# A change to a kernel

A Trainium2 kernel in raw Bass. Each change is traced through the code before it is run; then its result is given, and at the end why.

## The inputs

From the reference program:

~~~python
kernel_name = 'mk_flamingo_gated_d1_seqx_r8_84c938'
~~~

The reference program's inputs, by name, type and shape:

~~~text
x: float32 [32, 128, 128]
ctx_1024: float32 [32, 128, 128]
g_xattn: float32 [1]
g_ffn: float32 [1]
L0_xattn_W_qkv: float32 [128, 384]
L0_xattn_b_qkv: float32 [384]
L0_xattn_W_out: float32 [128, 128]
L0_xattn_b_out: float32 [128]
L0_ffn_Wg: float32 [128, 8]
L0_ffn_W1: float32 [8, 128, 512]
L0_ffn_b1: float32 [8, 512]
L0_ffn_W2: float32 [8, 512, 128]
L0_ffn_b2: float32 [8, 128]
~~~

## The kernel

This version passes the check below. Parts that the changes do not touch are left out, as marked.

~~~python
import struct
from contextlib import ExitStack
import concourse.bass as bass
from concourse import mybir
F32 = mybir.dt.float32
BF16 = mybir.dt.bfloat16
U32 = mybir.dt.uint32
ALU = mybir.AluOpType
ACT = mybir.ActivationFunctionType
AX = mybir.AxisListType
P = 128
GB = 4
EPS = 1e-5
Q_PARTS = (0, 0, 0, 1, 1, 2)
K_PARTS = (0, 1, 2, 0, 1, 0)
REC = 2 * P + 2
ONES_B = struct.unpack("<f", struct.pack("<I", 0x3F803F80))[0]
def flamingo_kernel(nc, x, ctx_in, g_xattn, g_ffn, w_qkv, b_qkv, w_out, b_out, wg, w1, b1, w2, b2, consts, out):
    B, L, D = x.shape
    E, _, F = w1.shape
    T = B * L
    CAP = -(-T // E)
    HEADS = 16
    HD = D // HEADS
    HV = 32
    SCALE = float(HD) ** -0.5
    NG = B // GB
    GT = GB * L
    SLOTS = len(Q_PARTS)
    HALF = P // 2
    HH = HEADS // 2
    KR = HALF - 2
    FC = F // P
    ET = CAP // P
    NONE = 2 * T
    FIRST, LAST = -8, 4 * (NG - 1) + 11
    assert L == P and D == P and CAP == 4 * P and F == 4 * P and E == 8
    with ExitStack() as ctx:
        def sb(name, shape, dt=F32):
            return ctx.enter_context(nc.sbuf_tensor(name, shape, dt))
        def ps(name, banks=2):
            return ctx.enter_context(nc.psum_tensor(name, [P, banks, 512], F32))
        def sem(name):
            return ctx.enter_context(nc.semaphore(name))
        def sem2(name):
            return [sem(name + "0"), sem(name + "1")]
        rec_dram = nc.dram_tensor("rec_dram", (T, REC), F32).ap()
        S = ps("S")
        TS = ps("TS")
        O = ps("O", 1)
        M = ps("M", 1)
        X = ps("X")
        cst = sb("cst", [P, 2 * P + GB * E + B])
        ident = cst[:, 0:P]
        iota = cst[:, 2 * P:2 * P + GB * E].rearrange("p (k e) -> p k e", e=E)
        token_code = cst[:, 2 * P + GB * E:]
# ... lines 57 to 72 left out
        zeros = sb("zeros", [P, REC])
        fence_v = sb("fence_v", [P, 5])
        fence_p = sb("fence_p", [P, 1])
        x_sb = sb("x_sb", [P, B, D])
# ... lines 77 to 94 left out
        rl = sb("rl", [P, HEADS])
        on = [sb(f"on{i}", [P, D]) for i in range(2)]
        onT = [sb(f"onT{i}", [P, L]) for i in range(2)]
        st2 = sb("st2", [P, GB, 6])
        mv2 = sb("mv2", [P, GB, 2])
        rs2 = sb("rs2", [P, 2, GB])
        rec = [sb(f"rec{i}", [P, GB, REC]) for i in range(3)]
        xn2T = sb("xn2T", [P, GT])
        lgs = sb("lgs", [P, GB, E])
        lmax = sb("lmax", [P, GB])
        ldif = sb("ldif", [P, GB, E])
        lexp = sb("lexp", [P, GB, E])
        lsum = sb("lsum", [P, GB])
# ... lines 108 to 110 left out
        seen = sb("seen", [P, E], BF16)
        seen_g = sb("seen_g", [P, E])
        at_e = sb("at_e", [P, GB, E])
        loc = sb("loc", [P, GB])
        over = sb("over", [P, GB])
        base = sb("base", [P, GB])
        slot = [sb(f"slot{i}", [P, GB], U32) for i in range(3)]
        w1s = [sb(f"w1s{i}", [P, F]) for i in range(2)]
        w2s = [sb(f"w2s{i}", [P, FC, D]) for i in range(2)]
        b1_all = sb("b1_all", [P, E, FC])
        b2_all = sb("b2_all", [P, E, D])
        b1_act = [sb(f"b1_act{i}", [P, 1, FC]) for i in range(2)]
        b1_dve = [sb(f"b1_dve{i}", [P, 1, FC]) for i in range(2)]
# ... lines 124 to 128 left out
        yb = sb("yb", [P, CAP])
        gate2 = [sb(f"gate2_{i}", [P, ET]) for i in range(2)]
        tok = [sb(f"tok{i}", [P, ET], U32) for i in range(2)]
        fin = [sb(f"fin{i}", [P, ET, D]) for i in range(2)]
        s_cst, s_wqkv, s_bias, s_late = sem("s_cst"), sem("s_wqkv"), sem("s_bias"), sem("s_late")
        s_zero, s_vset, s_tanh, s_pset, s_gain = sem("s_zero"), sem("s_vset"), sem("s_tanh"), sem("s_pset"), sem("s_gain")
        x_in = [sem(f"x_in{i}") for i in range(4)]
        c_in, m_in = sem2("c_in"), sem2("m_in")
        q_in, k_in = [sem(f"q_in{i}") for i in range(3)], [sem(f"k_in{i}") for i in range(3)]
        x1_out = [sem(f"x1_out{i}") for i in range(3)]
        sent = [sem(f"sent{i}") for i in range(3)]
        p_cT, p_xT, p_q, p_k, p_v = sem("p_cT"), sem("p_xT"), sem("p_q"), sem("p_k"), sem("p_v")
        g_zero = sem("g_zero")
        g_vals, a_pad, v_pad, g_pad = sem("g_vals"), sem("a_pad"), sem("v_pad"), sem("g_pad")
        p_back, a_O = sem("p_back"), sem("a_O")
        p_S, p_m, p_T, p_O, p_oT, p_at = sem("p_S"), sem("p_m"), sem("p_T"), sem("p_O"), sem("p_oT"), sem("p_at")
        p_nT, p_lg, p_pos = sem("p_nT"), sem("p_lg"), sem("p_pos")
# ... lines 146 to 149 left out
        v_rl, v_on, v_x1, v_st2, v_mv2, g_xn2 = sem("v_rl"), sem("v_on"), sem("v_x1"), sem("v_st2"), sem("v_mv2"), sem("g_xn2")
        v_lg, v_ldif, v_route, v_mask, v_pos, v_place, v_slot = (sem("v_lg"), sem("v_ldif"), sem("v_route"), sem("v_mask"),
                                                                sem("v_pos"), sem("v_place"), sem("v_slot"))
        g_e1, g_rs1, g_e2, g_rs2, g_xb, q_split, k_split = (sem("g_e1"), sem("g_rs1"), sem("g_e2"), sem("g_rs2"), sem("g_xb"),
                                                           sem("q_split"), sem("k_split"))
# ... lines 155 to 161 left out
        x_v = x.rearrange("b p d -> p b d")
        out_v = out.rearrange("b p d -> p b d")
# ... lines 164 to 166 left out
        def is_batch(n):
            return 0 <= n < B
        def is_group(g):
            return 0 <= g < NG
        BATCH_TASKS = ("m", "at", "back", "oT")
        def x_tasks(c):
            j, g = c % GB, c // GB
            first = {1: ("v", g), 2: ("cT", g + 2), 3: ("k", g + 2)}.get(j)
            third = {2: ("lg", g - 2), 3: ("pos", g - 2)}.get(j)
            if g + 2 == 0:
                first, third = (first, ("k", 0)) if j == 2 else (None if j == 3 else first, third)
            second = {1: ("nT", g - 2), 2: ("xT", g + 2), 3: ("q", g + 2)}.get(j)
            bank0 = [("at", c - 5), second]
            bank1 = [first, third]
            bank2 = [("m", c - 1), ("back", c - 4), ("oT", c - 4)]
            ok = lambda t: t is not None and (is_batch(t[1]) if t[0] in BATCH_TASKS else is_group(t[1]))
            return [[t for t in bank if ok(t)] for bank in (bank0, bank1, bank2)]
        before = {}
# ... lines 185 to 195 left out
        o_out = O[:, 0, 0:2 * L]
        def bank_free(eng, name, idx):
            t = before[(name, idx)]
            if t is not None:
                eng.wait_ge(emptied[t[0]], t[1] + 1)
        def split(eng, ops, side, H):
            p = H % 2
            eng.wait_ge((a_q, a_k)[side], H + 1)
            if H >= 1:
                eng.wait_ge((q_split, k_split)[side], H)
            first = parts[side][p][:, 0, :]
            ops.tensor_tensor(rest[side][:], full[side][:], first, ALU.subtract)
            ops.tensor_tensor(parts[side][p][:, 1, :], full[side][:], first, ALU.subtract).then_inc((q_rest, k_rest)[side], 1)
            eng.wait_ge((q_rest, k_rest)[side], H + 1)
            ops.tensor_tensor(parts[side][p][:, 2, :], rest[side][:], parts[side][p][:, 1, :],
                              ALU.subtract).then_inc((q_split, k_split)[side], 1)
        ZEROED = 8
        def zeros_sent(p):
            return 16 * len(range(p, ZEROED, 3))
        def run_steps(step_fn):
            for c in range(FIRST, LAST + 1):
                step_fn(c)
        block = ctx.enter_context(nc.Block())
        @block.sync
        def _(sp):
            sp.dma_start(x_sb[:, 0:GB, :], x_v[:, 0:GB, :]).then_inc(x_in[0], 16)
            sp.dma_start(c_sb[0][:], ctx_v[:, 0:GB, :]).then_inc(c_in[0], 16)
            sp.dma_start(cst[:], consts).then_inc(s_cst, 16)
            sp.dma_start(wqkv[:], w_qkv).then_inc(s_wqkv, 16)
            for i in range(2):
                for a in range(2):
                    at = i * D + a * HALF
                    sp.dma_start(bqk[a * HALF:(a + 1) * HALF, i:i + 1],
                                 b_qkv[at:at + HALF].rearrange("(h d o) -> d h o", d=HD, o=1),
                                 allow_slow_non_contiguous=True).then_inc(s_bias, 16)
            sp.dma_start(gains[:, 0:1], g_xattn.rearrange("(a n) -> a n", a=1).broadcast_to([P, 1])).then_inc(s_gain, 16)
            sp.dma_start(gains[:, 1:2], g_ffn.rearrange("(a n) -> a n", a=1).broadcast_to([P, 1])).then_inc(s_gain, 16)
            def load_w1(e):
                sp.dma_start(w1s[e % 2][:], w1[e]).then_inc(w1_in[e % 2], 16)
            def load_w2(e):
                sp.dma_start(w2s[e % 2][:], w2[e].rearrange("(f p) n -> p f n", p=P)).then_inc(w2_in[e % 2], 16)
            def late_loads():
                sp.dma_start(x_sb[:, GB:2 * GB, :], x_v[:, GB:2 * GB, :]).then_inc(x_in[1], 16)
                sp.dma_start(bv[:], b_qkv[2 * D:3 * D].rearrange("(a n) -> a n", a=1).broadcast_to([P, D])).then_inc(s_late, 16)
                sp.dma_start(bout[:], b_out.rearrange("(a n) -> a n", a=1).broadcast_to([P, D])).then_inc(s_late, 16)
                sp.dma_start(wout[:], w_out).then_inc(s_late, 16)
                sp.dma_start(wg_sb[:], wg).then_inc(s_late, 16)
            pieces = ([("k", s) for part in range(3) for s in range(SLOTS) if K_PARTS[s] == part] +
                      [("q", s) for s in range(SLOTS)])
            def pack(H, lo, hi):
# ... lines 246 to 254 left out
                for i in range(lo, hi):
                    side, s = pieces[i]
                    part = (K_PARTS if side == "k" else Q_PARTS)[s]
                    if i % SLOTS == 0:
                        sp.wait_ge(a_k if side == "k" else a_q, H + 1)
                    elif part == 1:
                        sp.wait_ge(k_rest if side == "k" else q_rest, H + 1)
                    elif part == 2:
                        sp.wait_ge(k_split if side == "k" else q_split, H + 1)
                    dst = (kp if side == "k" else qp)[H % 3][s:P:HD, :, :]
                    src = parts[side == "k"][H % 2][:, part, :]
                    sp.dma_start(dst, src).then_inc((k_in if side == "k" else q_in)[H % 3], 16)
            def step(c):
                j, g = c % GB, c // GB
                loads, stores = j == 0 and is_group(g + 2), j == 0 and is_group(g - 2)
                if is_batch(c - 1):
                    n, p = c - 1, (c - 1) % 2
                    G = n // GB
# ... lines 273 to 279 left out
                            pack(0, 0, 2 * SLOTS)
                    elif j < 3:
                        pack(g + 1, 4 * j, 4 * j + 4)
                if stores:
                    sp.wait_ge(v_x1, GB * (g - 2) + GB)
                    sl = bass.ds((g - 2) * GB, GB)
                    sp.dma_start(out_v[:, sl, :], rec[(g - 2) % 3][:, :, D:2 * D]).then_inc(x1_out[(g - 2) % 3], 16)
                if loads and g + 2 >= 1:
                    if g + 2 >= 2:
                        sp.wait_ge(p_cT, g + 1)
                    sp.dma_start(c_sb[g % 2][:], ctx_v[:, bass.ds((g + 2) * GB, GB), :]).then_inc(c_in[g % 2], 16)
                if c == -8:
                    late_loads()
                if c == -2:
                    sp.dma_start(x_sb[:, 2 * GB:3 * GB, :], x_v[:, 2 * GB:3 * GB, :]).then_inc(x_in[2], 16)
                if c == 0:
                    sp.dma_start(x_sb[:, 3 * GB:, :], x_v[:, 3 * GB:, :]).then_inc(x_in[3], 16)
                if c == B + 2:
                    for e in range(2):
                        load_w1(e)
                        load_w2(e)
                    sp.dma_start(b1_all[:], b1.rearrange("e (f p) -> p e f", p=P),
                                 allow_slow_non_contiguous=True).then_inc(b12_in, 16)
                    sp.dma_start(b2_all[:], b2.rearrange("(a e) n -> a (e n)", a=1).broadcast_to([P, E * D])).then_inc(b12_in, 16)
            run_steps(step)
            def load_xe(e):
                sp.dma_start(xe[e % 2][:], rec_v[e][:, :, 0:D]).then_inc(xe_in[e % 2], 16)
            def load_xr(e):
                sp.dma_start(xr[e % 2][:], rec_v[e][:, :, D:REC]).then_inc(xr_in[e % 2], 16)
            for p in range(3):
                sp.wait_ge(sent[p], zeros_sent(p) + 16 * GB * len(range(p, NG, 3)))
            for e in range(2):
                load_xe(e)
            for e in range(2):
                load_xr(e)
            sp.wait_ge(p_eT, 1)
            load_xe(2)
# ... lines 317 to 320 left out
                    sp.wait_ge(p_eT, e)
                    load_xe(e + 1)
                sp.wait_ge(p_Y, e - 1)
                load_w2(e)
                sp.wait_ge(v_fin, e - 1)
                load_xr(e)
            for p in range(3):
                sp.wait_ge(x1_out[p], 16 * len(range(p, NG, 3)))
            for p in range(2):
                sp.wait_ge(fin_out[p], 16 * ET * (E // 2))
        @block.tensor
        def _(pe):
            def group_task(name, idx):
                bank_free(pe, name, idx)
                if name == "cT":
                    pe.wait_ge(c_in[idx % 2], 16 * (idx // 2) + 16)
                    if idx == 0:
                        pe.wait_ge(s_cst, 16)
# ... lines 339 to 341 left out
                elif name == "xT":
                    pe.wait_ge(a_xn, idx + 1)
                    for k in range(GB):
                        mm = nc.tensor.transpose(X[:, 0, k * L:(k + 1) * L], xn[:, k, :], ident)
                    mm.then_inc(p_xT, 1)
                elif name == "k":
                    pe.wait_ge(a_cT, idx + 1)
                    if idx == 0:
                        pe.wait_ge(s_vset, 1)
                    nc.tensor.matmul(X[:, 1, :], wk_dh[:], cT[idx % 2][:], start=True, stop=True).then_inc(p_k, 1)
                elif name == "q":
                    pe.wait_ge(a_xT, idx + 1)
                    nc.tensor.matmul(X[:, 0, :], wq_dh[:], xnT[:], start=True, stop=True).then_inc(p_q, 1)
                elif name == "v":
                    for k in range(GB):
                        mm = nc.tensor.matmul(X[:, 1, k * L:(k + 1) * L], cT[idx % 2][:, k * L:(k + 1) * L],
                                              wqkv[:, 2 * D:3 * D], start=True, stop=True)
                    mm.then_inc(p_v, 1)
                elif name == "nT":
                    pe.wait_ge(g_xn2, idx + 1)
                    for k in range(GB):
                        mm = nc.tensor.transpose(X[:, 0, k * L:(k + 1) * L], rec[idx % 3][:, k, 0:D], ident)
                    mm.then_inc(p_nT, 1)
                elif name == "lg":
                    pe.wait_ge(a_nT, idx + 1)
                    for k in range(GB):
                        mm = nc.tensor.matmul(X[:, 1, k * E:(k + 1) * E], xn2T[:, k * L:(k + 1) * L], wg_sb[:],
                                              start=True, stop=True)
                    mm.then_inc(p_lg, 1)
                elif name == "pos":
                    pe.wait_ge(v_mask, idx + 1)
                    for k in range(GB):
                        o = X[:, 1, k * E:(k + 1) * E]
# ... lines 375 to 420 left out
            def step(c):
# ... lines 422 to 431 left out
                if is_batch(c - 1):
                    bank_free(pe, "m", c - 1)
                    pe.wait_ge(v_red, 4 * c)
                    nc.tensor.transpose(m_out, negm[(c - 1) % 2][:], ident).then_inc(p_m, 1)
                for t in at_q[0]:
                    group_task(t[0], t[1])
                if is_batch(c - 5):
                    bank_free(pe, "at", c - 5)
                    pe.wait_ge(a_oT, c - 4)
                    nc.tensor.matmul(X[:, 0, 0:D], onT[(c - 5) % 2][:], wout_g[:], start=True, stop=True).then_inc(p_at, 1)
                if is_batch(c - 3):
                    values(c - 3, 0, 0)
# ... lines 444 to 468 left out
            def turn(e):
                pe.wait_ge(xe_in[e % 2], 16 * (e // 2) + 16)
                if e >= 2:
                    pe.wait_ge(a_eT, e - 1)
                for t in range(ET):
                    mm = nc.tensor.transpose(S[:, e % 2, t * P:(t + 1) * P], xe[e % 2][:, t, 0:D], ident)
                mm.then_inc(p_eT, 1)
            def hidden(e):
                pe.wait_ge(a_eT, e + 1)
                pe.wait_ge(w1_in[e % 2], 16 * (e // 2) + 16)
                for f in range(FC):
                    if e >= 1:
                        pe.wait_ge(a_H if f % 2 == 0 else v_H, 2 * (e - 1) + f // 2 + 1)
                    bank = (TS[:, 0, :], O[:, 0, :], TS[:, 1, :], M[:, 0, :])[f]
                    nc.tensor.matmul(bank, w1s[e % 2][:, f * P:(f + 1) * P], xeT[e % 2][:], start=True, stop=True).then_inc(p_H, 1)
            def outputs(e):
                pe.wait_ge(a_H, 2 * e + 2)
                pe.wait_ge(v_H, 2 * e + 2)
                pe.wait_ge(w2_in[e % 2], 16 * (e // 2) + 16)
                if e >= 2:
                    pe.wait_ge(v_yb, e - 1)
                for t in range(ET):
                    for f in range(FC):
                        mm = nc.tensor.matmul(X[:, e % 2, t * P:(t + 1) * P], hid[e % 2][:, f, t * P:(t + 1) * P],
                                              w2s[e % 2][:, f, :], start=(f == 0), stop=(f == FC - 1))
                mm.then_inc(p_Y, 1)
# ... lines 495 to 508 left out
        def _(act):
            def proj(side, H):
                act.wait_ge((p_q, p_k)[side], H + 1)
                if H >= 1:
                    act.wait_ge((q_split, k_split)[side], H)
                bias = bq_s[:, 0:1] if side == 0 else bqk[:, 1:2]
                nc.scalar.activation(full[side][:], X[:, side, :], ACT.Identity, bias=bias,
                                     scale=(SCALE, 1.0)[side]).then_inc((a_qf, a_kf)[side], 1)
            def first_part(side, H):
                act.wait_ge((a_qf, a_kf)[side], H + 1)
                if H >= 2:
                    act.wait_ge((q_in, k_in)[side][(H - 2) % 3], 16 * SLOTS * ((H - 2) // 3 + 1))
                nc.scalar.activation(parts[side][H % 2][:, 0, :], full[side][:], ACT.Copy).then_inc((a_q, a_k)[side], 1)
            def normed1(H, ks):
                if ks[0] == 0:
                    act.wait_ge(v_nm, H + 1)
                    if H >= 1:
                        act.wait_ge(p_xT, H)
                for k in ks:
                    row = x_sb[:, bass.ds(H * GB + k, 1), :].rearrange("p o d -> p (o d)")
                    mm = nc.scalar.activation(xn[:, k, :], row, ACT.Identity, bias=nm1[:, k:k + 1], scale=rs1[:, 1, k:k + 1])
                return mm
            def exps(n, u, a):
                if n >= 2 and u == 0 and a == 0:
                    act.wait_ge(p_O, n - 1)
                act.wait_ge(p_T, 2 * (2 * n + u) + a + 1)
                first = (2 * a + u) * 4 * L
                nc.scalar.activation(prob[n % 2][:, first:first + 4 * L], TS[:, a, :], ACT.Exp).then_inc(a_exp, 1)
            def step(c):
# ... lines 538 to 554 left out
                if j == (2 if g + 2 else 1) and is_group(g + 2):
                    H = g + 2
# ... lines 557 to 576 left out
                if j == 2 and is_group(g + 2):
                    H = g + 2
                    act.wait_ge(p_xT, H + 1)
                    if H >= 1:
                        act.wait_ge(p_q, H)
                    nc.scalar.activation(xnT[:], X[:, 0, :], ACT.Copy).then_inc(a_xT, 1)
                if j == 3 and is_group(g + 2):
                    proj(0, g + 2)
                if j == 1 and is_group(g - 2):
                    G = g - 2
                    act.wait_ge(p_nT, G + 1)
                    nc.scalar.activation(xn2T[:], X[:, 0, :], ACT.Copy).then_inc(a_nT, 1)
                if j == 3 and is_group(g + 2) and g + 2 != 0:
                    first_part(1, g + 2)
                if j == 3 and is_group(g + 2):
                    first_part(0, g + 2)
# ... lines 593 to 596 left out
                        act.wait_ge(p_at, n - 1)
                    nc.scalar.activation(onT[n % 2][:], oT_out, ACT.Copy).then_inc(a_oT, 1)
                if j == 1 and g + 2 == 0:
                    normed1(0, (0, 1, 2, 3)).then_inc(a_xn, 1)
                elif j == 1 and is_group(g + 2):
                    normed1(g + 2, (0, 1))
                if j == 2 and is_group(g - 2):
                    G = g - 2
                    act.wait_ge(v_ldif, G + 1)
                    nc.scalar.activation(lexp[:], ldif[:], ACT.Exp).then_inc(a_lexp, 1)
            nc.scalar.memzero(qp[0][:]).then_inc(a_pad, 1)
            run_steps(step)
            def expert(e):
                p = e % 2
# ... lines 611 to 621 left out
            def load_b1(e):
                nc.scalar.activation(b1_act[e % 2][:], b1_all[:, bass.ds(e, 1), :], ACT.Copy)
# ... lines 624 to 628 left out
        def _(dve):
            V = nc.vector
            def fence(i):
                return V.tensor_tensor(fence_v[:, i:i + 1], ident[:, 0:1], ident[:, 0:1], ALU.mult)
            def top(n, u):
                if n >= 2 and u == 0:
                    dve.wait_ge(p_m, n - 1)
                for a in range(2):
                    dve.wait_ge(p_S, 2 * (2 * n + u) + a + 1)
                    first = a * HH + 4 * u
                    V.tensor_reduce(negm[n % 2][:, first:first + 4], S[:, a, :].rearrange("p (h k) -> p h k", k=L),
                                    AX.X, ALU.max, negate=True).then_inc(v_red, 1)
            def lower_part(n):
                dve.wait_ge(a_m, n + 1)
                V.tensor_tensor(mrow[n % 2][:, 1, :], m_out, mrow[n % 2][:, 0, :], ALU.subtract).then_inc(v_m, 1)
            def normalise(n):
                o = back_out.rearrange("p (h a v) -> p a h v", a=2, v=HV // 2)
                dve.wait_ge(p_back, n + 1)
                if n >= 1:
                    dve.wait_ge(v_on, n)
                V.reciprocal(rl[:].rearrange("p (a h) -> p a h", a=2), o[:, :, :, HD]).then_inc(v_rl, 1)
                dve.wait_ge(v_rl, n + 1)
                if n >= 2:
                    dve.wait_ge(p_oT, n - 1)
                for a in range(2):
                    mm = V.tensor_tensor(on[n % 2][:, a * HALF:(a + 1) * HALF].rearrange("p (h d) -> p h d", d=HD),
                                         o[:, a, :, 0:HD],
                                         rl[:, a * HH:(a + 1) * HH].unsqueeze(2).broadcast_to([P, HH, HD]), ALU.mult)
                mm.then_inc(v_on, 1)
            def residual(n):
                dve.wait_ge(p_at, n + 1)
                dve.wait_ge(g_xb, n // GB + 1)
                G, row1 = n // GB, rec[n // GB % 3][:, n % GB, D:2 * D]
                if n % GB == 0 and G >= 3:
                    dve.wait_ge(sent[G % 3], zeros_sent(G % 3) + 16 * GB * (G // 3))
                    dve.wait_ge(x1_out[G % 3], 16 * (G // 3))
                row = x_sb[:, bass.ds(n, 1), :].rearrange("p o d -> p (o d)")
                V.tensor_tensor(row1, X[:, 0, 0:D], row, ALU.add).then_inc(v_x1, 1)
                dve.wait_ge(v_x1, n + 1)
                V.bn_stats(st2[:, n % GB, :], row1).then_inc(v_st2, 1)
            def moments2(G):
                dve.wait_ge(v_st2, GB * G + GB)
                fence(1)
                for k in range(GB):
                    mm = V.bn_aggr(mv2[:, k, :], st2[:, k, :])
                mm.then_inc(v_mv2, 1)
            def moments1(H):
                if H >= 1:
                    dve.wait_ge(a_xn, H)
                else:
                    dve.wait_ge(x_in[0], 16)
                if H in (1, 2, 3):
                    dve.wait_ge(x_in[H], 16)
                fence(2)
                for k in range(GB):
                    row = x_sb[:, bass.ds(H * GB + k, 1), :].rearrange("p o d -> p (o d)")
                    mm = V.bn_stats(st1[:, k, :], row)
                mm.then_inc(v_st1, 1)
            def gathered1(H):
                dve.wait_ge(v_st1, H + 1)
                fence(4)
                for k in range(GB):
                    mm = V.bn_aggr(mv1[:, k, :], st1[:, k, :])
                mm.then_inc(v_mv1, 1)
            def offset1(H):
                dve.wait_ge(g_rs1, H + 1)
                V.scalar_tensor_tensor(nm1[:], mv1[:, :, 0], -1.0, rs1[:, 1, :], ALU.mult, ALU.mult).then_inc(v_nm, 1)
            def value_rows(G):
                dve.wait_ge(p_v, G + 1)
                if G == 0:
                    dve.wait_ge(g_vals, 4)
                if G >= 2:
                    dve.wait_ge(p_O, GB * (G - 2) + GB)
                for a in range(2):
                    to = vals[G % 2][:, :, a * HH:(a + 1) * HH, a * (HV // 2):a * (HV // 2) + HD]
                    val = X[:, 1, :].rearrange("p (k h d) -> p k h d", k=GB, d=HD)[:, :, a * HH:(a + 1) * HH, :]
                    bias = bv[:, a * HALF:(a + 1) * HALF].rearrange("p (h d) -> p h d", d=HD)
                    mm = V.tensor_tensor(to, val, bias.unsqueeze(1).broadcast_to([P, GB, HH, HD]), ALU.add)
                mm.then_inc(v_v, 1)
            ROUTE = 4
            def route(G):
                def done(i):
                    dve.wait_ge(v_route, ROUTE * G + i)
                dve.wait_ge(v_lg, G + 1)
                V.tensor_reduce(lmax[:], lgs[:], AX.X, ALU.max).then_inc(v_route, 1)
                V.tensor_reduce(seen_g[:], mask[:].rearrange("p k e -> p e k"), AX.X, ALU.add)
                done(1)
                V.tensor_tensor(cand[:], lgs[:], lmax[:].unsqueeze(2).broadcast_to([P, GB, E]), ALU.is_lt).then_inc(v_route, 1)
                V.tensor_tensor(ldif[:], lgs[:], lmax[:].unsqueeze(2).broadcast_to([P, GB, E]), ALU.subtract).then_inc(v_ldif, 1)
                done(2)
                V.scalar_tensor_tensor(cand[:], cand[:], float(E), iota, ALU.mult, ALU.add).then_inc(v_route, 1)
                V.tensor_tensor(seen[:], seen[:], seen_g[:], ALU.add)
                done(3)
                V.tensor_reduce(choice[:], cand[:], AX.X, ALU.min).then_inc(v_route, 1)
                done(4)
                V.tensor_tensor(mask[:], iota, choice[:].unsqueeze(2).broadcast_to([P, GB, E]), ALU.is_equal).then_inc(v_mask, 1)
            PLACE = 2
            def logits(G):
                dve.wait_ge(p_lg, G + 1)
                if G >= 1:
                    dve.wait_ge(v_slot, G)
                V.tensor_copy(lgs[:].rearrange("p k e -> p (k e)"), X[:, 1, 0:GB * E]).then_inc(v_lg, 1)
            def positions(G):
                dve.wait_ge(p_pos, G + 1)
                V.tensor_tensor(at_e[:].rearrange("p k e -> p (k e)"), X[:, 1, 0:GB * E],
                                mask[:].rearrange("p k e -> p (k e)"), ALU.mult).then_inc(v_pos, 1)
            def place(G):
                def done(i):
                    dve.wait_ge(v_place, PLACE * G + i)
                dve.wait_ge(v_pos, G + 1)
                dve.wait_ge(a_lexp, G + 1)
                V.tensor_reduce(loc[:], at_e[:], AX.X, ALU.add)
                V.tensor_reduce(lsum[:], lexp[:], AX.X, ALU.add).then_inc(v_place, 1)
                V.tensor_copy(rec[G % 3][:, :, 2 * D + 1], token_code[:, bass.ds(G * GB, GB)])
                done(1)
                V.tensor_scalar(over[:], loc[:], float(CAP), float(NONE), ALU.is_ge, ALU.mult)
                V.scalar_tensor_tensor(base[:], choice[:], float(CAP), loc[:], ALU.mult, ALU.add).then_inc(v_place, 1)
                V.reciprocal(rec[G % 3][:, :, 2 * D], lsum[:])
                done(2)
                V.tensor_tensor(slot[G % 3][:], base[:], over[:], ALU.add).then_inc(v_slot, 1)
            def ones_in(i):
                V.memset(kp[i][:].rearrange("p h n -> p (h n)").bitcast(F32), ONES_B).then_inc(v_pad, 1)
            def weights():
                dve.wait_ge(s_wqkv, 16)
                V.tensor_copy(wk_dh[:].rearrange("p (a d h) -> p a d h", a=2, d=HD),
                              wqkv[:, D:2 * D].rearrange("p (a h d) -> p a d h", a=2, d=HD))
                V.tensor_copy(wq_dh[:].rearrange("p (a d h) -> p a d h", a=2, d=HD),
                              wqkv[:, 0:D].rearrange("p (a h d) -> p a d h", a=2, d=HD)).then_inc(s_vset, 1)
            def step(c):
# ... lines 758 to 764 left out
                if is_batch(c - 5):
                    residual(c - 5)
                if is_batch(c - 4):
                    normalise(c - 4)
                if j == 0 and is_group(g - 2):
                    moments2(g - 2)
                if j == 1 and is_group(g + 2):
                    gathered1(g + 2)
                if c == -7:
                    weights()
                if is_batch(c):
                    top(c, 1)
                if j == 2 and is_group(g - 2):
                    logits(g - 2)
                if j == 3 and is_group(g - 2):
                    positions(g - 2)
                if j == 2 and is_group(g - 2):
                    route(g - 2)
                if j == 3 and is_group(g - 2):
                    place(g - 2)
                if c == -6:
                    split(dve, V, 1, 0)
                if c == -5:
                    split(dve, V, 0, 0)
                if j == 0 and is_group(g + 2):
                    moments1(g + 2)
                if j == 1 and is_group(g + 2):
                    offset1(g + 2)
                if c == -7:
                    dve.wait_ge(s_bias, 64)
                    V.tensor_scalar(bq_s[:], bqk[:, 0:1], SCALE, None, ALU.mult).then_inc(s_vset, 1)
                    ones_in(1)
            ones_in(0)
# ... lines 798 to 810 left out
            def relus(e):
                p = e % 2
                for f in (1, 3):
                    dve.wait_ge(p_H, 4 * e + f + 1)
                    if e >= 2 and f == 1:
                        dve.wait_ge(p_Y, e - 1)
                    if f == 1 and e < E - 1:
                        if e >= 1:
                            dve.wait_ge(v_H, 2 * e)
                        load_b1(e + 1)
                    V.tensor_scalar(hid[p][:, f, :], (O if f == 1 else M)[:, 0, :], b1_dve[p][:, 0, f:f + 1], 0.0, ALU.add, ALU.max).then_inc(v_H, 1)
            def load_b1(e):
                return V.tensor_copy(b1_dve[e % 2][:], b1_all[:, bass.ds(e, 1), :])
            def finish(e):
# ... lines 825 to 828 left out
                V.tensor_scalar(gate2[p][:], xr[p][:, :, D], tg[:, 1:2], None, ALU.mult).then_inc(v_gate2, 1)
                V.tensor_scalar(tok[p][:], xr[p][:, :, D + 1], -1.0, float(NONE), ALU.mult, ALU.add).then_inc(v_tok, 1)
                dve.wait_ge(p_Y, e + 1)
                if e >= 1:
                    dve.wait_ge(v_fin, e)
                V.tensor_tensor(yb[:].rearrange("p (t n) -> p t n", n=D), X[:, p, :].rearrange("p (t n) -> p t n", n=D),
                                b2_all[:, bass.ds(e, 1), :].broadcast_to([P, ET, D]), ALU.add).then_inc(v_yb, 1)
                dve.wait_ge(v_yb, e + 1)
                for t in range(ET):
# ... lines 838 to 849 left out
        def _(pool):
            G_ = nc.gpsimd
            def fence():
                return G_.tensor_tensor(fence_p[:], pool_c[:, 0, 0:1], pool_c[:, 0, 0:1], ALU.add).then_inc(g_fence, 1)
            def root(H, mv, rs, ready, e):
                pool.wait_ge(ready, H + 1)
                G_.tensor_tensor(rs[:, 0, :], mv[:, :, 1], pool_c[:, 0, :], ALU.add).then_inc(e, 1)
                pool.wait_ge(e, H + 1)
                return G_.tensor_tensor(rs[:, 1, :], rs[:, 0, :], pool_c[:, 1, :], ALU.pow)
            def norm2(G):
                to, spread = rec[G % 3][:, :, 0:D], [P, GB, D]
                root(G, mv2, rs2, v_mv2, g_e2)
                G_.tensor_tensor(to, rec[G % 3][:, :, D:2 * D], mv2[:, :, 0:1].broadcast_to(spread), ALU.subtract).then_inc(g_rs2, 1)
                pool.wait_ge(g_rs2, G + 1)
                G_.tensor_tensor(to, to, rs2[:, 1, :].unsqueeze(2).broadcast_to(spread), ALU.mult).then_inc(g_xn2, 1)
            def scatter(G):
                p = G % 3
                if G == 0:
                    for q in range(3):
                        pool.wait_ge(sent[q], zeros_sent(q))
                pool.wait_ge(v_slot, G + 1)
                if G == NG - 1:
                    pool.wait_ge(g_fence, NG - 1)
                fence()
                for k in range(GB):
                    G_.indirect_dma_start(rec_dram, bass.IndirectOffsetOnAxis(slot[p][:, k:k + 1], 0), rec[p][:, k, :], None,
                                          bounds_check=T - 1, oob_is_err=False).then_inc(sent[p], 16)
            def step(c):
                j, g = c % GB, c // GB
                if j == 0 and is_group(g - 2):
                    norm2(g - 2)
                if j == 0 and g - 3 == NG - 2:
                    scatter(NG - 2)
                if j == 1 and is_group(g + 2):
                    root(g + 2, mv1, rs1, v_mv1, g_e1).then_inc(g_rs1, 1)
                if c == -7:
                    for i in (1, 2):
                        G_.memset(qp[i][:].rearrange("p h n -> p (h n)").bitcast(F32), 0.0).then_inc(g_pad, 1)
                for i in ((c - 1,) if 0 <= c - 1 < ZEROED else ()):
                    zero_records(i)
                if j == 1 and is_group(g + 1) and g + 1 != 0:
                    split(pool, G_, 0, g + 1)
                if j == 2 and is_group(g + 1):
                    H = g + 1
                    pool.wait_ge(a_xn, H + 1)
                    if H <= 0:
                        pool.wait_ge(s_vset, 3)
                    rows = x_sb[:, bass.ds(H * GB, GB), :]
                    G_.tensor_tensor(rows, rows, bout_g[:].unsqueeze(1).broadcast_to([P, GB, D]), ALU.add).then_inc(g_xb, 1)
                if j == 3 and is_group(g + 2) and g + 2 != 0:
                    split(pool, G_, 1, g + 2)
                if j == 3 and is_group(g - 2) and g - 2 != NG - 2:
                    scatter(g - 2)
            def zero_records(i):
                pool.dma_start(rec_dram[i * (T // ZEROED):(i + 1) * (T // ZEROED), :].rearrange("(p a) c -> p a c", p=P),
                               zeros[:].unsqueeze(1).broadcast_to([P, T // P // ZEROED, REC])).then_inc(sent[i % 3], 16)
            G_.memset(pool_c[:, 0, :], EPS)
            G_.memset(pool_c[:, 1, :], -0.5).then_inc(s_pset, 1)
            G_.memset(zeros[:], 0.0).then_inc(s_zero, 1)
            pool.wait_ge(s_zero, 1)
            for i in range(2):
                G_.memset(vals[i][:], 0.0).then_inc(g_zero, 1)
            pool.wait_ge(g_zero, 2)
            for i in range(2):
                for a in range(2):
                    one = a * (HV // 2) + HD
                    G_.memset(vals[i][:, :, a * HH:(a + 1) * HH, one:one + 1], 1.0).then_inc(g_vals, 1)
            pool.wait_ge(s_pset, 1)
            run_steps(step)
            def rows_out(e):
                p = e % 2
                pool.wait_ge(v_fin, e + 1)
                pool.wait_ge(v_tok, e + 1)
                pool.wait_ge(g_fence, NG + e)
                fence()
                for t in range(ET):
                    G_.indirect_dma_start(out_rows, bass.IndirectOffsetOnAxis(tok[p][:, t:t + 1], 0), fin[p][:, t, :], None,
                                          bounds_check=T - 1, oob_is_err=False).then_inc(fin_out[p], 16)
            for p in range(3):
                pool.wait_ge(x1_out[p], 16 * len(range(p, NG, 3)))
            for e in range(E):
                rows_out(e)
_INS = ['x', 'ctx_1024', 'g_xattn', 'g_ffn', 'L0_xattn_W_qkv', 'L0_xattn_b_qkv', 'L0_xattn_W_out', 'L0_xattn_b_out',
        'L0_ffn_Wg', 'L0_ffn_W1', 'L0_ffn_b1', 'L0_ffn_W2', 'L0_ffn_b2']
def kernel(**inputs):
    import numpy as _np
# ... lines 936 to 940 left out
    for name in _INS:
        a = _np.ascontiguousarray(inputs[name])
        arrays[f"in_{name}_dram"] = a
        args.append(nc.dram_tensor(f"in_{name}_dram", a.shape, _mybir.dt.from_np(a.dtype), kind="ExternalInput").ap())
    n_b, n_e, n_k = inputs['x'].shape[0], inputs['L0_ffn_Wg'].shape[1], GB
    tokens = _np.arange(n_b * P, dtype=_np.float32).reshape(n_b, P).T
    consts = _np.concatenate([_np.eye(P), _np.triu(_np.ones((P, P)), 1),
                              _np.tile(_np.arange(n_e), (P, n_k)), 2 * n_b * P - tokens], axis=1).astype(_np.float32)
    arrays["in_consts_dram"] = consts
    args.append(nc.dram_tensor("in_consts_dram", consts.shape, _mybir.dt.float32, kind="ExternalInput").ap())
    shape = tuple(inputs['x'].shape)
    args.append(nc.dram_tensor("out_0_dram", shape, _mybir.dt.float32, kind="ExternalOutput").ap())
# ... lines 953 to 956 left out
~~~

## The check

Each version is built for the chip and then run in the instruction-level simulator with its race detector on. The run must end, and the outputs must be finite and agree with the reference within bounds. A version can fail by a data race, a semaphore race, a deadlock, NaN or inf, wrong values, a read of memory that it has not written, or a refusal by the build. The simulator fills memory that was never written with NaN and refuses most reads of bytes that still belong to an earlier tile.

## Change 1, to the kernel above

~~~diff
--- before.py
+++ after.py
@@ -33,7 +33,8 @@
     FC = F // P
     ET = CAP // P
     NONE = 2 * T
-    FIRST, LAST = -8, 4 * (NG - 1) + 11
+    FIRST, LAST = -8, 4 * (NG + 2) + 3
+    RB = 4
     assert L == P and D == P and CAP == 4 * P and F == 4 * P and E == 8
     with ExitStack() as ctx:
         def sb(name, shape, dt=F32):
@@ -98,7 +99,7 @@
         st2 = sb("st2", [P, GB, 6])
         mv2 = sb("mv2", [P, GB, 2])
         rs2 = sb("rs2", [P, 2, GB])
-        rec = [sb(f"rec{i}", [P, GB, REC]) for i in range(3)]
+        rec = [sb(f"rec{i}", [P, GB, REC]) for i in range(RB)]
         xn2T = sb("xn2T", [P, GT])
         lgs = sb("lgs", [P, GB, E])
         lmax = sb("lmax", [P, GB])
@@ -114,7 +115,7 @@
         loc = sb("loc", [P, GB])
         over = sb("over", [P, GB])
         base = sb("base", [P, GB])
-        slot = [sb(f"slot{i}", [P, GB], U32) for i in range(3)]
+        slot = [sb(f"slot{i}", [P, GB], U32) for i in range(RB)]
         w1s = [sb(f"w1s{i}", [P, F]) for i in range(2)]
         w2s = [sb(f"w2s{i}", [P, FC, D]) for i in range(2)]
         b1_all = sb("b1_all", [P, E, FC])
@@ -132,11 +133,11 @@
         fin = [sb(f"fin{i}", [P, ET, D]) for i in range(2)]
         s_cst, s_wqkv, s_bias, s_late = sem("s_cst"), sem("s_wqkv"), sem("s_bias"), sem("s_late")
         s_zero, s_vset, s_tanh, s_pset, s_gain = sem("s_zero"), sem("s_vset"), sem("s_tanh"), sem("s_pset"), sem("s_gain")
-        x_in = [sem(f"x_in{i}") for i in range(4)]
+        x_in = [sem(f"x_in{i}") for i in range(NG)]
         c_in, m_in = sem2("c_in"), sem2("m_in")
         q_in, k_in = [sem(f"q_in{i}") for i in range(3)], [sem(f"k_in{i}") for i in range(3)]
-        x1_out = [sem(f"x1_out{i}") for i in range(3)]
-        sent = [sem(f"sent{i}") for i in range(3)]
+        x1_out = [sem(f"x1_out{i}") for i in range(RB)]
+        sent = [sem(f"sent{i}") for i in range(RB)]
         p_cT, p_xT, p_q, p_k, p_v = sem("p_cT"), sem("p_xT"), sem("p_q"), sem("p_k"), sem("p_v")
         g_zero = sem("g_zero")
         g_vals, a_pad, v_pad, g_pad = sem("g_vals"), sem("a_pad"), sem("v_pad"), sem("g_pad")
@@ -172,10 +173,10 @@
         def x_tasks(c):
             j, g = c % GB, c // GB
             first = {1: ("v", g), 2: ("cT", g + 2), 3: ("k", g + 2)}.get(j)
-            third = {2: ("lg", g - 2), 3: ("pos", g - 2)}.get(j)
+            third = {1: ("lg", g - 3), 2: ("pos", g - 3)}.get(j)
             if g + 2 == 0:
                 first, third = (first, ("k", 0)) if j == 2 else (None if j == 3 else first, third)
-            second = {1: ("nT", g - 2), 2: ("xT", g + 2), 3: ("q", g + 2)}.get(j)
+            second = {0: ("nT", g - 3), 2: ("xT", g + 2), 3: ("q", g + 2)}.get(j)
             bank0 = [("at", c - 5), second]
             bank1 = [first, third]
             bank2 = [("m", c - 1), ("back", c - 4), ("oT", c - 4)]
@@ -211,7 +212,7 @@
                               ALU.subtract).then_inc((q_split, k_split)[side], 1)
         ZEROED = 8
         def zeros_sent(p):
-            return 16 * len(range(p, ZEROED, 3))
+            return 16 * len(range(p, ZEROED, RB))
         def run_steps(step_fn):
             for c in range(FIRST, LAST + 1):
                 step_fn(c)
@@ -283,17 +284,16 @@
                 if stores:
                     sp.wait_ge(v_x1, GB * (g - 2) + GB)
                     sl = bass.ds((g - 2) * GB, GB)
-                    sp.dma_start(out_v[:, sl, :], rec[(g - 2) % 3][:, :, D:2 * D]).then_inc(x1_out[(g - 2) % 3], 16)
+                    sp.dma_start(out_v[:, sl, :], rec[(g - 2) % RB][:, :, D:2 * D]).then_inc(x1_out[(g - 2) % RB], 16)
                 if loads and g + 2 >= 1:
                     if g + 2 >= 2:
                         sp.wait_ge(p_cT, g + 1)
                     sp.dma_start(c_sb[g % 2][:], ctx_v[:, bass.ds((g + 2) * GB, GB), :]).then_inc(c_in[g % 2], 16)
                 if c == -8:
                     late_loads()
-                if c == -2:
-                    sp.dma_start(x_sb[:, 2 * GB:3 * GB, :], x_v[:, 2 * GB:3 * GB, :]).then_inc(x_in[2], 16)
-                if c == 0:
-                    sp.dma_start(x_sb[:, 3 * GB:, :], x_v[:, 3 * GB:, :]).then_inc(x_in[3], 16)
+                if j == 2 and 2 <= g + 3 < NG:
+                    rows = slice((g + 3) * GB, (g + 4) * GB)
+                    sp.dma_start(x_sb[:, rows, :], x_v[:, rows, :]).then_inc(x_in[g + 3], 16)
                 if c == B + 2:
                     for e in range(2):
                         load_w1(e)
@@ -306,8 +306,8 @@
                 sp.dma_start(xe[e % 2][:], rec_v[e][:, :, 0:D]).then_inc(xe_in[e % 2], 16)
             def load_xr(e):
                 sp.dma_start(xr[e % 2][:], rec_v[e][:, :, D:REC]).then_inc(xr_in[e % 2], 16)
-            for p in range(3):
-                sp.wait_ge(sent[p], zeros_sent(p) + 16 * GB * len(range(p, NG, 3)))
+            for p in range(RB):
+                sp.wait_ge(sent[p], zeros_sent(p) + 16 * GB * len(range(p, NG, RB)))
             for e in range(2):
                 load_xe(e)
             for e in range(2):
@@ -324,8 +324,8 @@
                 load_w2(e)
                 sp.wait_ge(v_fin, e - 1)
                 load_xr(e)
-            for p in range(3):
-                sp.wait_ge(x1_out[p], 16 * len(range(p, NG, 3)))
+            for p in range(RB):
+                sp.wait_ge(x1_out[p], 16 * len(range(p, NG, RB)))
             for p in range(2):
                 sp.wait_ge(fin_out[p], 16 * ET * (E // 2))
         @block.tensor
@@ -360,7 +360,7 @@
                 elif name == "nT":
                     pe.wait_ge(g_xn2, idx + 1)
                     for k in range(GB):
-                        mm = nc.tensor.transpose(X[:, 0, k * L:(k + 1) * L], rec[idx % 3][:, k, 0:D], ident)
+                        mm = nc.tensor.transpose(X[:, 0, k * L:(k + 1) * L], rec[idx % RB][:, k, 0:D], ident)
                     mm.then_inc(p_nT, 1)
                 elif name == "lg":
                     pe.wait_ge(a_nT, idx + 1)
@@ -582,8 +582,8 @@
                     nc.scalar.activation(xnT[:], X[:, 0, :], ACT.Copy).then_inc(a_xT, 1)
                 if j == 3 and is_group(g + 2):
                     proj(0, g + 2)
-                if j == 1 and is_group(g - 2):
-                    G = g - 2
+                if j == 0 and is_group(g - 3):
+                    G = g - 3
                     act.wait_ge(p_nT, G + 1)
                     nc.scalar.activation(xn2T[:], X[:, 0, :], ACT.Copy).then_inc(a_nT, 1)
                 if j == 3 and is_group(g + 2) and g + 2 != 0:
@@ -600,8 +600,8 @@
                     normed1(0, (0, 1, 2, 3)).then_inc(a_xn, 1)
                 elif j == 1 and is_group(g + 2):
                     normed1(g + 2, (0, 1))
-                if j == 2 and is_group(g - 2):
-                    G = g - 2
+                if j == 1 and is_group(g - 3):
+                    G = g - 3
                     act.wait_ge(v_ldif, G + 1)
                     nc.scalar.activation(lexp[:], ldif[:], ACT.Exp).then_inc(a_lexp, 1)
             nc.scalar.memzero(qp[0][:]).then_inc(a_pad, 1)
@@ -658,16 +658,18 @@
             def residual(n):
                 dve.wait_ge(p_at, n + 1)
                 dve.wait_ge(g_xb, n // GB + 1)
-                G, row1 = n // GB, rec[n // GB % 3][:, n % GB, D:2 * D]
-                if n % GB == 0 and G >= 3:
-                    dve.wait_ge(sent[G % 3], zeros_sent(G % 3) + 16 * GB * (G // 3))
-                    dve.wait_ge(x1_out[G % 3], 16 * (G // 3))
+                G, row1 = n // GB, rec[n // GB % RB][:, n % GB, D:2 * D]
+                if n % GB == 0 and G >= RB:
+                    dve.wait_ge(sent[G % RB], zeros_sent(G % RB) + 16 * GB * (G // RB))
+                    dve.wait_ge(x1_out[G % RB], 16 * (G // RB))
                 row = x_sb[:, bass.ds(n, 1), :].rearrange("p o d -> p (o d)")
                 V.tensor_tensor(row1, X[:, 0, 0:D], row, ALU.add).then_inc(v_x1, 1)
                 dve.wait_ge(v_x1, n + 1)
                 V.bn_stats(st2[:, n % GB, :], row1).then_inc(v_st2, 1)
             def moments2(G):
                 dve.wait_ge(v_st2, GB * G + GB)
+                if G >= 1:
+                    dve.wait_ge(g_xn2, G)
                 fence(1)
                 for k in range(GB):
                     mm = V.bn_aggr(mv2[:, k, :], st2[:, k, :])
@@ -675,10 +677,7 @@
             def moments1(H):
                 if H >= 1:
                     dve.wait_ge(a_xn, H)
-                else:
-                    dve.wait_ge(x_in[0], 16)
-                if H in (1, 2, 3):
-                    dve.wait_ge(x_in[H], 16)
+                dve.wait_ge(x_in[H], 16)
                 fence(2)
                 for k in range(GB):
                     row = x_sb[:, bass.ds(H * GB + k, 1), :].rearrange("p o d -> p (o d)")
@@ -739,13 +738,13 @@
                 dve.wait_ge(a_lexp, G + 1)
                 V.tensor_reduce(loc[:], at_e[:], AX.X, ALU.add)
                 V.tensor_reduce(lsum[:], lexp[:], AX.X, ALU.add).then_inc(v_place, 1)
-                V.tensor_copy(rec[G % 3][:, :, 2 * D + 1], token_code[:, bass.ds(G * GB, GB)])
+                V.tensor_copy(rec[G % RB][:, :, 2 * D + 1], token_code[:, bass.ds(G * GB, GB)])
                 done(1)
                 V.tensor_scalar(over[:], loc[:], float(CAP), float(NONE), ALU.is_ge, ALU.mult)
                 V.scalar_tensor_tensor(base[:], choice[:], float(CAP), loc[:], ALU.mult, ALU.add).then_inc(v_place, 1)
-                V.reciprocal(rec[G % 3][:, :, 2 * D], lsum[:])
+                V.reciprocal(rec[G % RB][:, :, 2 * D], lsum[:])
                 done(2)
-                V.tensor_tensor(slot[G % 3][:], base[:], over[:], ALU.add).then_inc(v_slot, 1)
+                V.tensor_tensor(slot[G % RB][:], base[:], over[:], ALU.add).then_inc(v_slot, 1)
             def ones_in(i):
                 V.memset(kp[i][:].rearrange("p h n -> p (h n)").bitcast(F32), ONES_B).then_inc(v_pad, 1)
             def weights():
@@ -768,27 +767,28 @@
                     normalise(c - 4)
                 if j == 0 and is_group(g - 2):
                     moments2(g - 2)
-                if j == 1 and is_group(g + 2):
+                if j == 1 and is_group(g + 2) and g + 2 != 1:
                     gathered1(g + 2)
                 if c == -7:
                     weights()
                 if is_batch(c):
                     top(c, 1)
-                if j == 2 and is_group(g - 2):
-                    logits(g - 2)
-                if j == 3 and is_group(g - 2):
-                    positions(g - 2)
-                if j == 2 and is_group(g - 2):
-                    route(g - 2)
-                if j == 3 and is_group(g - 2):
-                    place(g - 2)
+                if j == 1 and is_group(g - 3):
+                    logits(g - 3)
+                    route(g - 3)
+                if j == 2 and is_group(g - 3):
+                    positions(g - 3)
+                    place(g - 3)
                 if c == -6:
                     split(dve, V, 1, 0)
+                    moments1(1)
                 if c == -5:
+                    gathered1(1)
                     split(dve, V, 0, 0)
-                if j == 0 and is_group(g + 2):
+                    offset1(1)
+                if j == 0 and is_group(g + 2) and g + 2 != 1:
                     moments1(g + 2)
-                if j == 1 and is_group(g + 2):
+                if j == 1 and is_group(g + 2) and g + 2 != 1:
                     offset1(g + 2)
                 if c == -7:
                     dve.wait_ge(s_bias, 64)
@@ -857,15 +857,15 @@
                 pool.wait_ge(e, H + 1)
                 return G_.tensor_tensor(rs[:, 1, :], rs[:, 0, :], pool_c[:, 1, :], ALU.pow)
             def norm2(G):
-                to, spread = rec[G % 3][:, :, 0:D], [P, GB, D]
+                to, spread = rec[G % RB][:, :, 0:D], [P, GB, D]
                 root(G, mv2, rs2, v_mv2, g_e2)
-                G_.tensor_tensor(to, rec[G % 3][:, :, D:2 * D], mv2[:, :, 0:1].broadcast_to(spread), ALU.subtract).then_inc(g_rs2, 1)
+                G_.tensor_tensor(to, rec[G % RB][:, :, D:2 * D], mv2[:, :, 0:1].broadcast_to(spread), ALU.subtract).then_inc(g_rs2, 1)
                 pool.wait_ge(g_rs2, G + 1)
                 G_.tensor_tensor(to, to, rs2[:, 1, :].unsqueeze(2).broadcast_to(spread), ALU.mult).then_inc(g_xn2, 1)
             def scatter(G):
-                p = G % 3
+                p = G % RB
                 if G == 0:
-                    for q in range(3):
+                    for q in range(RB):
                         pool.wait_ge(sent[q], zeros_sent(q))
                 pool.wait_ge(v_slot, G + 1)
                 if G == NG - 1:
@@ -878,8 +878,6 @@
                 j, g = c % GB, c // GB
                 if j == 0 and is_group(g - 2):
                     norm2(g - 2)
-                if j == 0 and g - 3 == NG - 2:
-                    scatter(NG - 2)
                 if j == 1 and is_group(g + 2):
                     root(g + 2, mv1, rs1, v_mv1, g_e1).then_inc(g_rs1, 1)
                 if c == -7:
@@ -898,11 +896,11 @@
                     G_.tensor_tensor(rows, rows, bout_g[:].unsqueeze(1).broadcast_to([P, GB, D]), ALU.add).then_inc(g_xb, 1)
                 if j == 3 and is_group(g + 2) and g + 2 != 0:
                     split(pool, G_, 1, g + 2)
-                if j == 3 and is_group(g - 2) and g - 2 != NG - 2:
-                    scatter(g - 2)
+                if j == 3 and is_group(g - 3):
+                    scatter(g - 3)
             def zero_records(i):
                 pool.dma_start(rec_dram[i * (T // ZEROED):(i + 1) * (T // ZEROED), :].rearrange("(p a) c -> p a c", p=P),
-                               zeros[:].unsqueeze(1).broadcast_to([P, T // P // ZEROED, REC])).then_inc(sent[i % 3], 16)
+                               zeros[:].unsqueeze(1).broadcast_to([P, T // P // ZEROED, REC])).then_inc(sent[i % RB], 16)
             G_.memset(pool_c[:, 0, :], EPS)
             G_.memset(pool_c[:, 1, :], -0.5).then_inc(s_pset, 1)
             G_.memset(zeros[:], 0.0).then_inc(s_zero, 1)
@@ -925,8 +923,8 @@
                 for t in range(ET):
                     G_.indirect_dma_start(out_rows, bass.IndirectOffsetOnAxis(tok[p][:, t:t + 1], 0), fin[p][:, t, :], None,
                                           bounds_check=T - 1, oob_is_err=False).then_inc(fin_out[p], 16)
-            for p in range(3):
-                pool.wait_ge(x1_out[p], 16 * len(range(p, NG, 3)))
+            for p in range(RB):
+                pool.wait_ge(x1_out[p], 16 * len(range(p, NG, RB)))
             for e in range(E):
                 rows_out(e)
 _INS = ['x', 'ctx_1024', 'g_xattn', 'g_ffn', 'L0_xattn_W_qkv', 'L0_xattn_b_qkv', 'L0_xattn_W_out', 'L0_xattn_b_out',
~~~

### Trace

1. The diff, hunk by hunk.
- Constants: `LAST` becomes 4*(NG+2)+3; `RB = 4`.
- `rec` and `slot`: 3 buffers to 4.
- Semaphores: `x_in` NG, `x1_out` and `sent` RB.
- `x_tasks`: nT to j=0, lg to j=1, pos to j=2, all for group g-3.
- `zeros_sent` and the sync stores: modulo RB. x loads: one group at each j=2.
- Sync, tensor and Pool readers of `rec`: modulo RB.
- ACT: xn2T copy to j=0, lexp to j=1, both g-3.
- DVE `residual`, `place`: modulo RB; `moments2`: a wait on `g_xn2`; `moments1`: always waits `x_in[H]`.
- DVE step: logits+route at j=1, positions+place at j=2; group 1's moments at c=-6 and -5.
- Pool: `scatter(g-3)` at j=3; the special NG-2 scatter is gone.

2. Sizes. CAP = 4*128 and E = 8 give T = 4096, B = 32, NG = 8. `LAST` goes from 39 to 43. Group 7 then runs nT at c=40, lg at 41, pos at 42 and scatter at 43, so nothing is cut off. SBUF grows by one `rec`, 4*258*4 = 4128 bytes per partition, plus a 16-byte `slot`. Six semaphores are added. Some declarations are left out, so neither total can be formed; the printed buffers are far from the 208 KiB that the Trainium skill calls usable.

3. `sent` counts. `zero_records(i)` uses `sent[i % RB]`: two per semaphore, 32. `scatter(0)` at c=15 waits for 32 on all four; the eight zero DMAs were issued at c=1..8 on the same Pool program. `residual` for G=4 waits `sent[0]` for 32+16*4*1 = 96, which is the two zeros and the four DMAs of scatter(0). Can another increment fill it? The next one is scatter(4), which needs `v_slot` 5, behind this residual. The wait therefore means all landed. The final wait is 32+128 = 160 = 32+4*16*2.

4. Buffer lifetimes. `rec[0]` is rewritten by group 4 from c=21; scatter(0) is issued at c=15 and the store at c=8. G=7 is written at c=33, scatter(3) at c=27. `x1_out[0]` at 16 is store(0) alone, since store(4) follows residuals 16..19. `slot[G%4]` is rewritten later still, after the same `sent` wait. Does scatter(G) see norm2's columns? `v_slot` ← `v_pos` ← `p_pos` ← `v_mask` ← `v_lg` ← `p_lg` ← `a_nT` ← `p_nT` ← `g_xn2`: yes.

5. Waits lost with the shift. `mv2` was protected because logits(G-1) preceded moments2(G) on DVE; now logits(G-1) comes a step after moments2(G). The new `dve.wait_ge(g_xn2, G)` restores that: norm2(G-1)'s last read of mv2 precedes its increment. `rs2` is rewritten only after `v_mv2`, which is behind the same wait. `xn2T`: ACT rewrites it after `p_nT` G+1, issued on PE behind lg(G-1); the Trainium skill says matmuls complete in program order, so lg has read it.

6. Routing buffers. `lgs`: logits(G) waits `v_slot` G. `ldif`: that same wait implies place(G-1) saw `a_lexp` G, so ACT has read it. `lexp`: ACT waits `v_ldif` G+1, behind lsum(G-1). `mask` and `seen`, read by PE pos(G-1): positions(G-1) waited `p_pos` before route(G). route directly after logits waits `v_lg`; its inner `done` waits are unaltered.

7. Group 1's early moments. DVE at c=-6: `moments1(1)` waits `a_xn` 1 (ACT c=-7, from `v_nm` 1, DVE c=-7) and `x_in[1]` (issued in `late_loads` at c=-8). At c=-5 `gathered1(1)` signals `v_mv1` 2, then `offset1(1)` waits `g_rs1` 2. Pool issues root(1) only at its c=-3: does Pool get there? Its printed steps -6..-4 hold nothing: split is excluded for group 0 and g+1 is negative at c=-6. After c=-7's memsets it meets root(1), which needs just `v_mv1` 2. No cycle. The split in between waits `a_q` 1, from ACT c=-5, which needs `a_xT` and `p_q` of group 0 and nothing of group 1.

8. Overwrites by this early path. `mv1`: Pool root(0) and offset1(0) finished before `a_xn` 1. `rs1` and `nm1`: ACT's normed1(0) finished at `a_xn` 1, and `v_mv1` 2 is behind it. For c=-4 and -3, the old moments1, gathered1 and offset1 calls all carry `g + 2 != 1`, so no count is doubled. moments1(2) at c=0 waits `a_xn` 2, which needs `v_nm` 2. Fine.

9. x loads. `2 <= g + 3 < NG` at j=2: group 2 at c=-2, group 3 at c=2, group 7 at c=18. They are first used by moments1 at c=0, 4 and 20. Group 1 comes from `late_loads`, group 0 from the start. Pool adds bout to a group after `a_xn` H+1, behind that load.

10. PSUM X at j=0. Bank 0 lists `at`(c-5) then nT(g-3), so nT waits residual(c-5), an early DVE action of the step. `g_xn2` for g-3 was produced a whole group earlier. ACT's copy waits `p_nT` before its oT copy, just as it did at j=1 with the same pair in the bank; at(c-5) needs `a_oT` of the batch c-5, copied an ACT step earlier. The next `at` waits through `bank_free`.

11. PSUM X bank 1. j=1: v(g), lg(g-3); j=2: cT(g+2), pos(g-3); j=3: k(g+2). Could logits deadlock against value_rows? lg waits `v_v` of group g, and logits stands on DVE in the same step. The call of `value_rows` and PE's order of tasks are left out; the call can only be in the lines ahead of `residual`, thus ahead of logits if it is at j=1. A call at j=2 would lock, but no printed line shows that. positions at j=2 waits pos, behind cT's emptying by ACT, the shape that lg had before. `place` needs `a_lexp` from ACT at j=1, which waits `v_ldif` and, before it, normed1's `v_nm`; DVE reaches offset1 in j=1 after route without ACT's lexp.

12. Tail. SP's loads of xe wait all four `sent`. scatter(7) waits `g_fence` 7, the fences of scatters 0..6; `rows_out(e)` waits 8+e, matching. outputs(0) writes X bank 0 after `a_H`, behind ACT's last xn2T copy; outputs(1) is behind `v_H`, hence behind positions(7).

13. Weighing. Ring counts, lost orderings and the early moments all close on printed waits. The riskiest new access is moments2's rewrite of `mv2`, closed by `dve.wait_ge(g_xn2, G)`. What remains is a possible deadlock at j=1 from the unseen place of `value_rows` or of PE's tasks. The forecast is a pass.

Verdict before the run: it passes the check (chance of passing: 79 in 100).

### Result

The version passed the check. It also gave the right result on a Trainium2 chip.

## Why change 1 passed

A near version failed with a data race:

~~~text
RaceCondition: Single-core race (core 0)
WRITE(mv2) without proper synchronization with prior op READ(mv2) which is Pool instruction #131, but this WRITE is only synchronized with Pool instructions through #124.
Prior Instruction I-6032 :  PL TensorTensor wait:S[v_mv2]>=6 out=[dt.float32@rs2_set:[[8, 128], [1, 4]]] in=[dt.float32@mv2_set+1:[[8, 128], [2, 4]], dt.float32@pool_c_set:[[8, 128], [1, 4]]] op=AluOpType.add  update:S[g_e2]++1
Current Instruction I-5492 : DVE BNStatsAggregate out=[dt.float32@mv2_set:[[8, 128], [1, 2]]] in=[dt.float32@st2_set:[[24, 128], [1, 6]]] 
~~~

From that version to this one:

~~~diff
--- before.py
+++ after.py
@@ -669,4 +669,6 @@
             def moments2(G):
                 dve.wait_ge(v_st2, GB * G + GB)
+                if G >= 1:
+                    dve.wait_ge(g_xn2, G)
                 fence(1)
                 for k in range(GB):
~~~

The easiest place to break was `mv2`, a single buffer. DVE's `moments2(G)` writes it. Pool's `norm2(G)` reads it twice: in `root`, as `mv[:, :, 1]`, and in the subtraction, as `mv2[:, :, 0:1]`.

In the earlier kernel `logits(G-1)` and `positions(G-1)` stood on DVE before `moments2(G)`. Their waits on `p_lg` and `p_pos` rest, through nT, on `g_xn2`. The change moves them to j=1 and j=2 of the next group, after `moments2(G)` at j=0, so that cover is gone.

The new `dve.wait_ge(g_xn2, G)` replaces it. Pool increments `g_xn2` to G at the end of `norm2(G-1)`, and that last instruction follows a wait on `g_rs2`, which the subtraction reading `mv2` increments; the `root` read is covered by the wait on `g_e2`. So both reads are complete.

The near version lacks only these two lines. Its message names the pair: Pool's `TensorTensor` with `wait:S[v_mv2]>=6`, the `root` read of group 5, against DVE's `BNStatsAggregate` writing `mv2`, which is the first `bn_aggr` of `moments2(6)`. DVE was synchronized with Pool only through #124, and the read is #131. The rule comes from the message and the code: an overwrite needs a wait that covers the other engine's read.

The trace in hindsight. Step 5 decided it: it saw that the cover for `mv2` was lost and that the new wait restores it, which the near version's race confirms. Step 10 says `at` "needs `a_oT` of the batch c-5, copied an ACT step earlier"; this agrees with `pe.wait_ge(a_oT, c - 4)`. Step 2 says "Six semaphores are added": `x_in` goes from 4 to 8, `x1_out` and `sent` from 3 to 4 each, so six is right.

Step 11 left open the place of `value_rows` and PE's task order, both in left-out lines; step 2 left the space total open. The pass settles both for the build and the simulator, and the chip gave the right result.

To carry over. When work that reads a single buffer's results is moved later on one engine, check whether its waits also guarded the next overwrite of that buffer against another engine's read, and find the wait that now does so.
